# A change to a kernel

A Trainium2 kernel in raw Bass. Each change is traced through the code before it is run; then its result is given, and at the end why.

## The kernel

This version passes the check below. Parts that the changes do not touch are left out, as marked.

~~~python
from contextlib import ExitStack
import concourse.bass as bass
from concourse import mybir
ALU = mybir.AluOpType
ACT = mybir.ActivationFunctionType
AX = mybir.AxisListType.X
F32 = mybir.dt.float32
F32R = mybir.dt.float32r
BF16 = mybir.dt.bfloat16
I32 = mybir.dt.int32
P = 128
B = 8
T = 112
S2 = 375
D = 256
DC = D // P
R = B * T
# ... lines 18 to 27 left out
    def __init__(self, nc, ctx, st, phase, words=ARENA, side="left"):
        self.nc, self.ctx, self.phase, self.words = nc, ctx, phase, words
        self.arena = ctx.enter_context(nc.sbuf_tensor(f"{phase}_arena", [P, words], F32, side=side)) if words else None
        self.banks = st["banks"]
        self.at, self.bank = 0, 0
        self.used = st["semaphores"]
    def sb(self, name, shape, dt=F32):
        size = 1
# ... lines 36 to 50 left out
    def ps(self, name, banks=1):
        first = self.bank
        self.bank += banks
        assert self.bank <= 8
        return self.banks[:, first, :] if banks == 1 else self.banks[:, first:first + banks, :]
    def sem(self, name):
        self.used.append(self.nc.alloc_semaphore(name=f"{self.phase}_{name}"))
        return self.used[-1]
def recycle_semaphores(nc, st, most=90):
# ... lines 60 to 63 left out
def split_product(pe, out, stationary, moving, start, stop):
    (sh, sl), (mh, ml) = stationary, moving
    pe.matmul(out, sh, mh, start=start, stop=False)
    pe.matmul(out, sh, ml, start=False, stop=False)
    return pe.matmul(out, sl, mh, start=False, stop=stop)
def broadcast_rows(ap, rows):
    return bass.AP(tensor=ap.tensor, offset=ap.offset, ap=[[0, rows], *[list(d) for d in ap.ap]])
# ... lines 71 to 76 left out
    def __init__(self, m, st, twice=False):
        st["turn"], st["ahead"], st["powered"] = 1 - st["turn"], self.ROWS, self.ROWS
        self.x, self.half, self.twice = st["x"], st["half"], twice
        self.stats, self.mv, self.ve, self.rstd = st["norms"][st["turn"]]
        self.stats_done, self.mv_done, self.ve_done = m.sem("f_stats_done"), m.sem("f_mv_done"), m.sem("f_ve_done")
# ... lines 82 to 91 left out
    def gather(self, dve, b):
        dve.wait_ge(self.stats_done, b + 1)
        dve.bn_aggr(self.mv[:, b, :], self.stats[:, b, :]).then_inc(self.mv_done, 1)
    def power(self, pool):
        rows = slice(0, self.ROWS)
# ... lines 97 to 99 left out
    def __init__(self, m, st, out, banks, twice=False, affine=None, place=None):
        self.x, self.ident, self.out = st["x"], st["ident"], out
# ... lines 102 to 104 left out
        self.xn = place if place is not None else m.sb("n_xn", [T, B, D])
# ... lines 106 to 120 left out
        rest = slice(self.powered, B)
        pool.wait_ge(self.ve_done, 1)
        pool.tensor_tensor(self.rstd[:, rest], self.ve[:, rest], self.half[:, rest], ALU.pow).then_inc(self.rstd_done, 1)
    def vector_statistics(self, dve):
        for n, b in enumerate(range(self.ahead, B)):
            dve.bn_stats(self.stats[:, b, :], self.x[:, b, :]).then_inc(self.stats_done, 1)
        for n, b in enumerate(range(self.ahead, B)):
            dve.wait_ge(self.stats_done, n + 1)
            dve.bn_aggr(self.mv[:, b, :], self.stats[:, b, :]).then_inc(self.mv_done, 1)
        dve.wait_ge(self.mv_done, B - self.ahead)
        add_epsilon(dve, self.ve[:, self.ahead:B], self.mv[:, self.ahead:B, 1], self.twice).then_inc(self.ve_done, 1)
# ... lines 132 to 139 left out
    def vector_output(self, dve):
        self.vector_rows(dve)
        self.vector_turned(dve)
# ... lines 143 to 162 left out
def narrow_attention(nc, st, phase, io, wq, wk, wv, wo, qb, kb, vb, ob, group=None, mask=None, gate=0, next_twice=False, spare=None):
    x, ident, tg, banks = st["x"], st["ident"], st["tanh_g"], st["banks"]
# ... lines 165 to 187 left out
    ordered = first + [later[n] for n in sorted(later)]
    place = {p: j for j, p in enumerate(ordered)}
# ... lines 190 to 198 left out
        raw = [m.sb(f"raw{u}", [P, DC, S2]) for u in range(2)]
# ... lines 200 to 202 left out
        xs, qm = m.sb("xs", [P, DC, R]), m.sb("qm", [P, DC, 2, R])
# ... lines 204 to 210 left out
        total, inv = m.sb("total", [T, 2, H]), m.sb("inv", [T, 2, H])
# ... lines 212 to 222 left out
        raw_loaded = [m.sem(f"raw_loaded{u}") for u in range(2)]
# ... lines 224 to 227 left out
        w_high = {n: m.sem(f"w_{n}_high") for n in "kv"}
        w_low = {n: m.sem(f"w_{n}_low") for n in "kv"}
# ... lines 230 to 238 left out
        norm = Normalized(m, st, xs, [banks[:, j, :] for j in range(4)])
# ... lines 240 to 500 left out
            def low_weights(n):
                dve.wait_ge(w_high[n], 1)
                dve.tensor_tensor(w_parts[n][1][:], w_raw[n], w_parts[n][0][:].bitcast(F32),
                                  ALU.subtract).then_inc(w_low[n], 1)
# ... lines 505 to 644 left out
def wide_attention(nc, st, phase, xT, io, wq, wk, wv, wo, latent_gb, ctx_gb, gate=0):
    x, ident, tg, headmask, banks = st["x"], st["ident"], st["tanh_g"], st["headmask"], st["banks"]
# ... lines 647 to 649 left out
    INNER, MC, STEPS = wq.shape[1], 8, 8
    PAIRS = STEPS * B
    SCALE = 0.125
    AHEAD, KR, PR = 3, 4, 3
# ... lines 654 to 660 left out
        rest = [("V", g % STEPS, g // STEPS)] if g < PAIRS else []
# ... lines 662 to 670 left out
    ordered = first + [p for keys, rest in steps for p in keys + rest]
    place = {p: j for j, p in enumerate(ordered)}
# ... lines 673 to 679 left out
        xs = [m.rounded(f"x_{k}", [P, DC, R]) for k in ("high", "low")]
# ... lines 681 to 686 left out
        raw = m.sb("raw", [P, DC, S2])
        rows = [m.sb(f"rows{u}", [CR, 3, D]) for u in range(2)]
# ... lines 689 to 693 left out
        negmax, total, inv = (m.sb(n, [T, 4, 2]) for n in ("negmax", "total", "inv"))
# ... lines 695 to 700 left out
        w_high = {n: m.sem(f"w_{n}_high") for n in "kqv"}
        w_low = {n: m.sem(f"w_{n}_low") for n in "kqv"}
        rows_loaded = [m.sem(f"rows_loaded{u}") for u in range(2)]
        small_loaded, cleared, evened = m.sem("small_loaded"), m.sem("cleared"), m.sem("evened")
        x_loaded, g_loaded, tanh_made, ident_made = (m.sem(n) for n in ("x_loaded", "g_loaded", "tanh_made", "ident_made"))
        ctx_high, ctx_low, lat_copied, x_high, x_low = (m.sem(n) for n in (
            "ctx_high", "ctx_low", "lat_copied", "x_high", "x_low"))
# ... lines 708 to 714 left out
        norm = Normalized(m, st, xT, [banks[:, j, :] for j in range(4)], True, latent_gb,
                          late_place[0:T, 0:B * D].rearrange("t (b d) -> t b d", b=B))
# ... lines 717 to 855 left out
            def turn(n):
                for s in range(2):
                    pe.wait_ge(p_ready, 2 * n + s + 1)
                    if n:
                        pe.wait_ge(pt_copied, 2 * n - 1 + s)
                    for c in range(NC):
                        mm = pe.transpose(psT[s][0:SZ, c * T:(c + 1) * T], prob[n % PR][s][:, SZ * c:SZ * c + SZ],
                                          ident[0:T, 0:T])
                    mm.then_inc(t_ready, 1)
# ... lines 865 to 933 left out
            def low_weights(n):
                dve.wait_ge(w_high[n], 1)
                dve.tensor_tensor(w_parts[n][1][:], w_raw[n], w_parts[n][0][:].bitcast(F32),
                                  ALU.subtract).then_inc(w_low[n], 1)
# ... lines 938 to 1076 left out
def single_attention(nc, st, phase, io, wq, wk, wv, gate=1):
    x, ident, tg, banks = st["x"], st["ident"], st["tanh_g"], st["banks"]
    NC = 3
    SCALE = 1.0 / 16
    ctxT, ctx_rows = io["ctxT"], io["ctx"]
    with ExitStack() as ctx:
        m = Memory(nc, ctx, st, phase, words=ARENA)
        mix = m.sb("mix", [P, DC, D])
        xs, qs = (m.sb(n, [P, DC, R]) for n in ("xs", "qs"))
        wqs, wks, wvs, wqT, wkT = (m.sb(n, [P, DC, D]) for n in ("wq", "wk", "wv", "wqT", "wkT"))
        raw = [m.sb(f"raw{b}", [P, DC, S2]) for b in range(B)]
        rows = [m.sb(f"rows{b}", [CR, NC, D]) for b in range(B)]
# ... lines 1089 to 1091 left out
        negmax, total, inv, gain = (m.sb(n, [T, B]) for n in ("negmax", "total", "inv", "gain"))
        psS, psT, psU, psV = ([banks[:, 2 * n + u, :] for u in range(2)] for n in range(4))
        wq_loaded, wk_loaded, wv_loaded = (m.sem(n) for n in ("wq_loaded", "wk_loaded", "wv_loaded"))
        raw_loaded, rows_loaded = ([m.sem(f"{n}{b}") for b in range(B)] for n in ("raw_loaded", "rows_loaded"))
# ... lines 1096 to 1102 left out
        norm = Normalized(m, st, xs, [banks[:, j, :] for j in range(4)])
# ... lines 1104 to 1125 left out
        def _(pe):
# ... lines 1127 to 1144 left out
            def turn(b):
                pe.wait_ge(exp_done, b + 1)
                if b > 1:
                    pe.wait_ge(t_moved, b - 1)
                for c in range(NC):
                    mm = pe.transpose(psT[b % 2][0:CR, c * T:(c + 1) * T], prob[b % 2][:, CR * c:CR * c + CR],
                                      ident[0:T, 0:T])
                mm.then_inc(t_ready, 1)
# ... lines 1153 to 1281 left out
def low_rank_ffn(nc, st, xT, io, gate=4):
# ... lines 1283 to 1285 left out
    with ExitStack() as ctx:
# ... lines 1287 to 1301 left out
        y_ready, y_added = m.sem("y_ready"), m.sem("y_added")
        norm = Normalized(m, st, xT, psA)
# ... lines 1304 to 1321 left out
        def _(pe):
# ... lines 1323 to 1343 left out
            for b in range(B):
                pe.wait_ge(q_copied, b // (B // 2) + 1)
                after(pe, y_added, b - 3)
                pe.matmul(psA[b % 4][0:T, 0:D], qT[:, b * T:(b + 1) * T], v2[:],
                          start=True, stop=True).then_inc(y_ready, 1)
# ... lines 1349 to 1357 left out
        def _(dve):
# ... lines 1359 to 1368 left out
            for b in range(B):
                dve.wait_ge(y_ready, b + 1)
# ... lines 1371 to 1375 left out
def shift_ffn(nc, st, xT, io, gate=5):
    x, tg = st["x"], st["tanh_g"]
    with ExitStack() as ctx:
# ... lines 1379 to 1381 left out
        rest = m.sb("rest", [P, 2, DC])
# ... lines 1383 to 1394 left out
        norm = Normalized(m, st, xT, psA)
# ... lines 1396 to 1408 left out
        def _(dve):
# ... lines 1410 to 1413 left out
            dve.tensor_scalar(rest[:], mu[:], -1.0, 1.0, ALU.mult, ALU.add).then_inc(rest_made, 1)
# ... lines 1415 to 1465 left out
        def _(act):
# ... lines 1467 to 1469 left out
            for b in range(B):
                act.wait_ge(r_ready, b + 1)
# ... lines 1472 to 1480 stand in the diff
        def place(*shape):
            words = 1
            for n in shape:
                words *= n
            view = scratch[0:T, self.at:self.at + words]
            self.at += words
            names = "abcd"[:len(shape)]
            if len(shape) > 1:
                view = view.rearrange(f"t ({' '.join(names)}) -> t {' '.join(names)}", **dict(zip(names, shape)))
# ... lines 1490 to 1496 stand in the diff
        self.one = m.sb("r_one", [T, 2, B, E])
        self.rev, self.before = m.sb("r_rev", [T, B, E]), m.sb("r_before", [T, E, E])
        self.row_at, self.starts = m.sb("r_row_at", [T, size]), m.sb("r_starts", [T, blocks + 2])
# ... lines 1500 to 1503 left out
        self.top, self.itop, self.max, self.sum, self.inv = (m.sb(f"r_{n}", [T, B]) for n in (
            "top", "itop", "max", "sum", "inv"))
        self.best, self.first = m.sb("r_best", [T, 2, B]), m.sb("r_first", [T, 2, B])
# ... lines 1507 to 1513 stand in the diff
        self.lists = m.sb("r_lists", [T, 2 * B, 2, blocks], BF16)
        self.token_f = m.sb("r_token_f", [P, size // P, blocks])
        self.token = m.sb("r_token", [P, size // P, blocks], I32)
# ... lines 1517 to 1527 stand in the diff
    def gpsimd(self, pool):
        E, s = self.E, self.s_consts
# ... lines 1530 to 1555 left out
    def tensor_count(self, pe):
        E = self.E
# ... lines 1558 to 1566 left out
    def tensor_lists(self, pe):
        W = 2 * self.blocks
        for h in range(self.size // P):
            for n in range(2 * B):
                pe.wait_ge(self.s_hot_made, n + 1)
# ... lines 1572 to 1577 stand in the diff
        act.wait_ge(self.s_shifted_done, 1)
        act.activation(self.e, self.shifted, ACT.Exp, scale=CAP).then_inc(self.s_e_done, 1)
    def vector(self, dve):
        E, K, step = self.E, self.blocks, self.s_step
        count = [0]
        def stepped(op):
            op.then_inc(step, 1)
            count[0] += 1
        def settle():
            dve.wait_ge(step, count[0])
# ... lines 1588 to 1593 left out
        dve.tensor_tensor(self.shifted, self.capped, wide(self.max), ALU.subtract).then_inc(self.s_shifted_done, 1)
# ... lines 1595 to 1620 left out
        settle()
        dve.tensor_scalar(self.best, self.best, self.st["tanh_g"][0:T, self.gate:self.gate + 1], None, ALU.mult
# ... lines 1623 to 1630 stand in the diff
        stepped(dve.tensor_tensor(self.before_more, self.before, self.more.unsqueeze(1).to_broadcast([T, E, E]), ALU.mult))
        settle()
# ... lines 1633 to 1647 left out
        dve.tensor_copy(self.expert, self.expert_f).then_inc(self.s_expert_made, 1)
        dve.tensor_copy(self.slot_index, self.slot).then_inc(self.s_slot_made, 1)
# ... lines 1650 to 1658 left out
        stepped(dve.tensor_scalar(self.lists[:, :, 1, :], self.inside, self.t_at, None, ALU.mult))
        settle()
# ... lines 1661 to 1684 stand in the diff
        m = Memory(nc, ctx, st, "f2", words=ARENA - 12 * SLAB - 4 * DC * SIZE - 4 * IC * SIZE)
        up_w = [[m.rounded(f"up{u}_{k}", [P, 2, DC, I]) for k in ("high", "low")] for u in range(2)]
# ... lines 1687 to 1721 stand in the diff
                return [w[:].rearrange("p c d -> p (c d)") for w in down_w[k % 2]]
# ... lines 1723 to 1770 stand in the diff
            low_weights(pool, 0, 0, 4)
            low_weights(pool, 0, 1, 4)
            pool.wait_ge(x_stored, 16)
            pool.wait_ge(norm.turned, 2 * DC)
# ... lines 1775 to 1789 stand in the diff
                                            bass.IndirectOffsetOnAxis(routing.slot_index[:, B * k + b:B * k + b + 1], 0)
                                            ).then_inc(got_loaded[b], 16)
# ... lines 1792 to 1954 stand in the diff
                    if k:
                        dve.wait_ge(added, 2 * b + 1)
                    dve.scalar_tensor_tensor(x[:, b, :], got[:, k, b, :], routing.best[:, k, b:b + 1], x[:, b, :],
                                             ALU.mult, ALU.add).then_inc(added, 1)
# ... lines 1959 to 1967 stand in the diff
                if b + 2 < B:
                    gathered(b + 2)
                returned(b)
                if b:
                    dve.wait_ge(finished, b)
                    follow.row(dve, b - 1)
ROUND = 1.5 * 2.0 ** 23
class QuantizedWeights:
    QUARTERS = 4
    def __init__(self, nc, ctx, st, io):
        self.io = io
        self.HID = HID = io["L3_ffn_w1T"].shape[1]
        self.HC = HID // P
        SLAB = DC * HID
        self.slab = SLAB
        m = Memory(nc, ctx, dict(st, semaphores=[]), "qw", words=3 * SLAB + 3 * HID + 3 * D + P + 44, side="right")
# ... lines 1984 to 1988 left out
        self.total, self.mean, self.scale = (m.sb(n, [P, 2]) for n in ("total", "mean", "scale"))
# ... lines 1990 to 2001 left out
    def scalar(self, act, j):
# ... lines 2003 to 2005 left out
        part = slice(h * self.slab // 2, (h + 1) * self.slab // 2)
# ... lines 2007 to 2012 left out
    def vector(self, dve, ps, tg):
        dve.tensor_reduce(self.total, ps[:, 0:4].rearrange("p (k h) -> p k h", h=2), AX, ALU.add).then_inc(self.step, 1)
        dve.wait_ge(self.step, 1)
        dve.tensor_scalar(self.mean, self.total, 1.0 / (D * self.HID), 1e-5, ALU.mult, ALU.max).then_inc(self.step, 1)
        dve.wait_ge(self.step, 2)
        dve.reciprocal(self.scale, self.mean).then_inc(self.scaled, 1)
        dve.tensor_scalar(self.gained, self.mean[:, 1:2], tg, None, ALU.mult).then_inc(self.step, 1)
# ... lines 2020 to 2023 left out
    def gpsimd(self, pool, j):
        op, piece = j % 3, j // 3
        k, f = piece // self.QUARTERS, piece % self.QUARTERS
        part = slice(f * self.slab // self.QUARTERS, (f + 1) * self.slab // self.QUARTERS)
# ... lines 2028 to 2039 left out
    STEPS = 6 * QUARTERS
def quantized_ffn(nc, st, qw, out, gate=7):
    x, ident = st["x"], st["ident"]
    HID, HC = qw.HID, qw.HC
    q1 = qw.q[0].rearrange("p (c n) -> p c n", c=DC)
    q2 = qw.q[1].rearrange("p (c n) -> p c n", c=HC)
    with ExitStack() as ctx:
        m = Memory(nc, ctx, st, "f3", words=26000)
        norm = Normalized(m, st, None, [], twice=True)
# ... lines 2049 to 2056 left out
        total, negmean, spread, ve, rstd = (m.sb(n, [T, B]) for n in ("total", "negmean", "spread", "ve", "rstd"))
        psU = [m.ps(f"psU{j}", 2) for j in range(2)]
        psX = m.ps("psX")[:, 0:DC * T].rearrange("p (c t) -> p c t", t=T)
        psZ = m.ps("psZ", 2)[:, :, 0:HC // 2 * T].rearrange("p k (c t) -> p k c t", t=T)
        psY = m.ps("psY")
        h_step, h_ready, h_undone, h_whole, h_turned, h_moved, h_diag = (m.sem(n) for n in (
# ... lines 2063 to 2067 left out
        y_ready, y_added, stored = m.sem("y_ready"), m.sem("y_added"), m.sem("stored")
# ... lines 2069 to 2076 left out
        def _(pool):
            def diagonal(place, undo, b, undone, sem, busy):
# ... lines 2079 to 2081 left out
                pool.tensor_scalar(place[b % 2], ident[0:T, 0:T], undo[:, b:b + 1], None, ALU.mult).then_inc(sem, 1)
# ... lines 2083 to 2094 left out
        def _(pe):
            def turn_rows(b):
# ... lines 2097 to 2101 left out
                mm.then_inc(h_turned, 1)
# ... lines 2103 to 2109 left out
            def up(b):
                pe.wait_ge(h_moved, b + 1)
                for f in range(2):
                    for c in range(DC):
                        mm = pe.matmul(psU[b % 2][0:T, f, :], hT[b % 2][:, c, :], q1[:, c, 512 * f:512 * f + 512],
                                       start=False, stop=(c == DC - 1))
                mm.then_inc(u_ready, 1)
            def turn_hidden(b):
                pe.wait_ge(z_whole, b + 1)
                if b:
                    pe.wait_ge(z_moved, b)
                for c in range(HC):
                    mm = pe.transpose(psZ[:, c // (HC // 2), c % (HC // 2), :], z[b % 3][:, c * P:(c + 1) * P],
                                      ident[0:T, 0:T])
                mm.then_inc(z_turned, 1)
            def down(b):
                pe.wait_ge(z_diag, b + 1)
                if b:
                    pe.wait_ge(y_added, b)
                pe.matmul(psY[0:T, 0:D], diag2[b % 2], qw.b2, start=True, stop=False)
                pe.wait_ge(z_moved, b + 1)
                for c in range(HC):
                    mm = pe.matmul(psY[0:T, 0:D], zT[b % 2][:, c, :], q2[:, c, :],
                                   start=False, stop=(c == HC - 1))
                mm.then_inc(y_ready, 1)
# ... lines 2135 to 2151 left out
        def _(act):
# ... lines 2153 to 2161 left out
            def gelu(b):
                act.wait_ge(u_ready, b + 1)
                if b > 2:
                    act.wait_ge(z_turned, b - 2)
                act.activation(z[b % 3], psU[b % 2][0:T, :, :].rearrange("t f n -> t (f n)"), ACT.Gelu,
                               scale=back1[:, b:b + 1], accum_out=total[:, b:b + 1]).then_inc(gelu_done, 1)
# ... lines 2168 to 2204 left out
        def _(dve):
            def rows(b):
# ... lines 2207 to 2270 left out
def flamingo_program(nc, io, out, layers=range(8)):
    with ExitStack() as ctx:
        def sb(name, shape):
            return ctx.enter_context(nc.sbuf_tensor(name, shape, F32))
        st = dict(x=sb("x", [T, B, D]), ident=sb("ident", [P, P]), tanh_g=sb("tanh_g", [P, 8]),
                  headmask=sb("headmask", [P, 8]),
                  banks=ctx.enter_context(nc.psum_tensor("banks", [P, 8, 512], F32)),
# ... lines 2278 to 2280 left out
        xT = sb("xT", [P, DC, R])
# ... lines 2282 to 2317 left out
        elif name in swap:
# ... lines 2319 to 2322 left out
def kernel(**inputs):
# ... lines 2324 to 2329 left out
    io = {name: nc.dram_tensor(f"in_{name}", a.shape, _mybir.dt.from_np(a.dtype), kind="ExternalInput").ap()
# ... lines 2331 to 2335 left out
~~~

## The check

Each version is built for the chip and then run in the instruction-level simulator with its race detector on. The run must end, and the outputs must be finite and agree with the reference within bounds. A version can fail by a data race, a semaphore race, a deadlock, NaN or inf, wrong values, a read of memory that it has not written, or a refusal by the build. The simulator fills memory that was never written with NaN and refuses most reads of bytes that still belong to an earlier tile.

## Change 1, to the kernel above

~~~diff
--- before.py
+++ after.py
@@ -1472,9 +1472,10 @@
                 act.activation(r[:, b, :], psR[b % 4][0:T, 0:D], ACT.Sigmoid).then_inc(r_done, 1)
 CAP = 30.0
 class Assignment:
-    def __init__(self, m, st, xT, wgT, ps, size, blocks, gate=6):
+    def __init__(self, m, st, xT, wgT, ps, size, blocks, late, gate=6):
         self.wgT, self.xT, self.st, self.gate = wgT, xT, st, gate
-        self.size, self.blocks = size, blocks
+        self.size, self.blocks, self.late = size, blocks, late
+        self.spans = (R + size - 1) // size
         self.E = E = wgT.shape[1]
         scratch = xT[:].rearrange("p c r -> p (c r)")
         self.at = 0
@@ -1490,7 +1491,7 @@
             return view
         (self.capped, self.shifted, self.e, self.p, self.eq1, self.w1, self.p2, self.eq2, self.w2,
          self.base) = (place(B, E) for n in range(10))
-        self.over, self.before_more, self.picked = place(E, 3), place(E, E), place(2, B, E)
+        self.over, self.before_more, self.picked = place(E, self.spans - 1), place(E, E), place(2, B, E)
         self.reached, self.inside = place(2 * B, blocks + 1), place(2 * B, blocks)
         assert self.at <= scratch.shape[1]
         self.wg = m.sb("r_wg", [P, DC, E])
@@ -1507,7 +1508,9 @@
         self.more, self.start, self.last = (m.sb(f"r_{n}", [T, E]) for n in ("more", "start", "last"))
         self.slot, self.block_of, self.row = (m.sb(f"r_{n}", [T, 2 * B]) for n in ("slot", "block_of", "row"))
         self.row_b = m.sb("r_row_b", [T, size], BF16)
-        self.last_w, self.last_weight = m.sb("r_last_w", [T, 2, B]), m.sb("r_last_weight", [T, B])
+        self.part = [m.sb(f"r_part{j}", [T, 2 * B], BF16) for j in range(3)]
+        self.remain = [m.sb(f"r_remain{j}", [T, 2 * B]) for j in range(2)]
+        self.weights, self.slot_weight = m.sb("r_weights", [T, 2 * B, 3, late], BF16), m.sb("r_slot_weight", [P, late])
         self.slot_index = m.sb("r_slot_index", [T, 2 * B], I32)
         self.passed, self.expert_f = m.sb("r_passed", [1, blocks, E - 1]), m.sb("r_expert_f", [1, blocks])
         self.expert = m.sb("r_expert", [1, blocks], I32)
@@ -1517,11 +1520,14 @@
         self.psL = ps[0:T, 0:B * E].rearrange("p (b e) -> p b e", e=E)
         self.psC = ps[0:T, B * E:2 * B * E + E]
         self.psT = ps[:, 256:256 + size // P * 2 * blocks]
+        self.psW = ps[:, 384:384 + 3 * late]
         (self.s_loaded, self.s_consts, self.s_l_ready, self.s_capped_done, self.s_shifted_done, self.s_e_done,
          self.s_step, self.s_sel_made, self.s_counted, self.s_expert_made, self.s_hot_made, self.s_listed,
-         self.s_token_made, self.s_slot_made, self.s_weighted) = (m.sem(f"r_{n}") for n in (
+         self.s_token_made, self.s_slot_made, self.s_weighted, self.s_parts_made, self.s_weights_listed,
+         self.s_slot_weighted) = (m.sem(f"r_{n}") for n in (
              "loaded", "consts", "l_ready", "capped_done", "shifted_done", "e_done", "step", "sel_made", "counted",
-             "expert_made", "hot_made", "listed", "token_made", "slot_made", "weighted"))
+             "expert_made", "hot_made", "listed", "token_made", "slot_made", "weighted", "parts_made", "weights_listed",
+             "slot_weighted"))
         self.hot = None
     def sync(self, sp):
         sp.dma_start(self.wg[:], self.wgT.rearrange("(c p) e -> p c e", p=P)).then_inc(self.s_loaded, 16)
@@ -1572,6 +1578,12 @@
                 mm = pe.matmul(self.psT[:, h * W:(h + 1) * W], self.hot[:, n, P * h:P * h + P],
                                self.lists[:, n].rearrange("t s k -> t (s k)"), start=(n == 0), stop=(n == 2 * B - 1))
         mm.then_inc(self.s_listed, 1)
+    def tensor_weights(self, pe):
+        pe.wait_ge(self.s_parts_made, 3)
+        for n in range(2 * B):
+            mm = pe.matmul(self.psW, self.hot[:, n, 0:P], self.weights[:, n].rearrange("t j h -> t (j h)"),
+                           start=(n == 0), stop=(n == 2 * B - 1))
+        mm.then_inc(self.s_weights_listed, 1)
     def scalar(self, act):
         act.wait_ge(self.s_l_ready, 1)
         act.activation(self.capped, self.psL, ACT.Tanh, scale=1.0 / CAP).then_inc(self.s_capped_done, 1)
@@ -1623,8 +1635,8 @@
                           ).then_inc(self.s_weighted, 1)
         dve.wait_ge(self.s_counted, 1)
         total = self.psC[:, B * E:(B + 1) * E]
-        stepped(dve.tensor_tensor(self.over, total.unsqueeze(2).to_broadcast([T, E, 3]),
-                                  self.starts[:, 1:4].unsqueeze(1).to_broadcast([T, E, 3]), ALU.is_gt))
+        stepped(dve.tensor_tensor(self.over, total.unsqueeze(2).to_broadcast([T, E, self.spans - 1]),
+                                  self.starts[:, 1:self.spans].unsqueeze(1).to_broadcast([T, E, self.spans - 1]), ALU.is_gt))
         settle()
         stepped(dve.tensor_reduce(self.more, self.over, AX, ALU.add))
         settle()
@@ -1661,24 +1673,36 @@
         for n in range(2 * B):
             dve.tensor_scalar(self.hot[:, n, :], self.row_b, self.row[:, n:n + 1], None, ALU.is_equal
                               ).then_inc(self.s_hot_made, 1)
-        stepped(dve.tensor_tensor(self.last_w, self.inside[:, :, K - 1].rearrange("t (k b) -> t k b", k=2), self.best,
-                                  ALU.mult))
-        settle()
-        dve.tensor_tensor(self.last_weight, self.last_w[:, 0, :], self.last_w[:, 1, :], ALU.add
-                          ).then_inc(self.s_weighted, 1)
         dve.wait_ge(self.s_listed, 1)
         stepped(dve.tensor_reduce(self.token_f, self.psT.rearrange("p (h s k) -> p h k s", s=2, k=K), AX, ALU.add))
         settle()
         dve.tensor_scalar(self.token, self.token_f, -1.0, 0.0, ALU.add, ALU.max).then_inc(self.s_token_made, 1)
+        whole = self.best.rearrange("t k b -> t (k b)")
+        dve.wait_ge(self.s_weighted, 1)
+        for j in range(3):
+            stepped(dve.tensor_copy(self.part[j], whole))
+            settle()
+            if j < 2:
+                stepped(dve.tensor_tensor(self.remain[j], whole, self.part[j], ALU.subtract))
+                whole = self.remain[j]
+                settle()
+            dve.tensor_tensor(self.weights[:, :, j, :], self.inside[:, :, K - self.late:K],
+                              self.part[j].unsqueeze(2).to_broadcast([T, 2 * B, self.late]), ALU.mult
+                              ).then_inc(self.s_parts_made, 1)
+        dve.wait_ge(self.s_weights_listed, 1)
+        dve.tensor_reduce(self.slot_weight, self.psW.rearrange("p (j h) -> p h j", j=3), AX, ALU.add
+                          ).then_inc(self.s_slot_weighted, 1)
 def sparse_ffn(nc, st, xT, io):
     x, ident = st["x"], st["ident"]
     E, _, I = io["L2_ffn_w1T"].shape
     IC = I // P
-    SIZE = 256
-    HALVES = SIZE // P
+    SIZE = P
     BLOCKS = (2 * R + E * SIZE - 1) // SIZE
-    GROUPS = IC // 2
+    LATE = 2
+    HI = I // 2
+    QC = HI // P
     SLAB = DC * I
+    RING = 5
     rows_dram = nc.dram_tensor("f2_rows", (R, D), F32).ap()
     y_dram = nc.dram_tensor("f2_y", (BLOCKS * SIZE, D), F32).ap()
     with ExitStack() as ctx:
@@ -1687,35 +1711,35 @@
         down_w = [[m.rounded(f"down{u}_{k}", [P, IC, D]) for k in ("high", "low")] for u in range(2)]
         xs = [[m.rounded(f"x{u}_{k}", [P, DC, SIZE]) for k in ("high", "low")] for u in range(2)]
         hs = [[m.rounded(f"h{u}_{k}", [P, IC, SIZE]) for k in ("high", "low")] for u in range(2)]
-        raw_place = m.sb("raw", [P, 3 * SLAB])
-        raw = [raw_place[:, j * SLAB:(j + 1) * SLAB] for j in range(3)]
-        gel_place = m.sb("gel", [P, 4 * 2 * SIZE])
-        gel, gated = ([gel_place[:, (2 * n + j) * 2 * SIZE:(2 * n + j + 1) * 2 * SIZE] for j in range(2)] for n in range(2))
+        raw_place = m.sb("raw", [P, RING * SLAB])
+        raw = [raw_place[:, j * SLAB:(j + 1) * SLAB] for j in range(RING)]
+        gel_place = m.sb("gel", [P, 4 * HI])
+        gel, gated = ([gel_place[:, (2 * n + j) * HI:(2 * n + j + 1) * HI] for j in range(2)] for n in range(2))
         zeros = m.sb("zeros", [P, D])
-        rows_place = m.sb("rows", [P, 4 * HALVES * D])
-        rows, ys = ([rows_place[:, (2 * n + j) * HALVES * D:(2 * n + j + 1) * HALVES * D].rearrange(
-            "p (h d) -> p h d", h=HALVES) for j in range(2)] for n in range(2))
+        rows_place = m.sb("rows", [P, B * D])
+        rows, ys = ([rows_place[:, (2 * n + j) * D:(2 * n + j + 1) * D] for j in range(2)] for n in range(2))
         got = raw_place[0:T, 0:2 * B * D].rearrange("t (k b d) -> t k b d", k=2, b=B)
         xn = rows_place[0:T, :].rearrange("t (b d) -> t b d", b=B)
-        ps1, ps3 = ([m.ps(f"{n}_{j}") for j in range(3)] for n in ("ps1", "ps3"))
+        ps1, ps3, psH = ([m.ps(f"{n}_{j}") for j in range(2)] for n in ("ps1", "ps3", "psH"))
         psX, psY = m.ps("psX"), m.ps("psY")
-        spread = xT[:].rearrange("p c r -> p (c r)").rearrange("p (h r) -> p h r", h=HALVES)
-        back = [ps1[0], ps1[1], ps3[0], ps3[1]]
-        norm = Normalized(m, st, xT, ps1 + ps3[:1], place=xn)
+        spread = xT[:].rearrange("p c r -> p (c r)").rearrange("p (h r) -> p h r", h=LATE)
+        back = ps1 + ps3
+        norm = Normalized(m, st, xT, ps1 + ps3, place=xn)
         follow = Following(m, st)
         st["powered"] = 0
-        routing = Assignment(m, st, xT, io["L2_ffn_wgT"], psY, SIZE, BLOCKS)
-        routing.hot = gel_place[0:T, :].bitcast(BF16).rearrange("t (n s) -> t n s", n=2 * B)
-        raw_loaded, w_high, w_low = ([m.sem(f"{n}{j}") for j in range(3)] for n in ("raw_loaded", "w_high", "w_low"))
+        routing = Assignment(m, st, xT, io["L2_ffn_wgT"], psY, SIZE, BLOCKS, LATE)
+        routing.hot = gel_place[0:T, :].bitcast(BF16)[:, 0:2 * B * SIZE].rearrange("t (n s) -> t n s", n=2 * B)
+        raw_loaded = [m.sem(f"raw_loaded{j}") for j in range(RING)]
+        w_high, w_low = ([m.sem(f"{n}{j}") for j in range(3)] for n in ("w_high", "w_low"))
         rows_loaded, y_stored = ([m.sem(f"{n}{j}") for j in range(2)] for n in ("rows_loaded", "y_stored"))
         got_loaded = [m.sem(f"got_loaded{b}") for b in range(B)]
         x_stored, x_turned, x_high, x_low = (m.sem(n) for n in ("x_stored", "x_turned", "x_high", "x_low"))
         up_ready, gel_done, gated_done = m.sem("up_ready"), m.sem("gel_done"), m.sem("gated_done")
-        h_high, h_low = m.sem("h_high"), m.sem("h_low")
-        y_ready, y_moved, added = m.sem("y_ready"), m.sem("y_moved"), m.sem("added")
+        h_turned, h_high, h_low = m.sem("h_turned"), m.sem("h_high"), m.sem("h_low")
+        y_ready, y_moved, late_moved, added, finished = (m.sem(n) for n in (
+            "y_ready", "y_moved", "late_moved", "added", "finished"))
         zeroed, zeros_stored, placed, spread_made, back_ready = (m.sem(n) for n in (
             "zeroed", "zeros_stored", "placed", "spread_made", "back_ready"))
-        last_moved, finished = m.sem("last_moved"), m.sem("finished")
         block = ctx.enter_context(nc.Block())
         def slab_parts(k, s):
             if s == 2:
@@ -1723,48 +1747,48 @@
             return [w[:, s].rearrange("p c i -> p (c i)") for w in up_w[k % 2]]
         def low_weights(eng, k, s, parts=1):
             high, rest = slab_parts(k, s)
+            whole = raw[(3 * k + s) % RING]
             eng.wait_ge(w_high[s], k + 1)
             for j in range(parts):
                 part = slice(j * SLAB // parts, (j + 1) * SLAB // parts)
-                op = eng.tensor_tensor(rest[:, part], raw[s][:, part], high[:, part].bitcast(F32), ALU.subtract)
+                op = eng.tensor_tensor(rest[:, part], whole[:, part], high[:, part].bitcast(F32), ALU.subtract)
             op.then_inc(w_low[s], 1)
         @block.sync
         def _(sp):
             def load(k, e):
                 for s, z in enumerate(("L2_ffn_w1T", "L2_ffn_w3T", "L2_ffn_w2T")):
-                    if k:
-                        sp.wait_ge(w_low[s], k)
-                    sp.dma_start(raw[s].rearrange("p (c i) -> p c i", c=DC if s < 2 else IC),
+                    n = 3 * k + s
+                    if n >= RING:
+                        sp.wait_ge(w_low[(n - RING) % 3], (n - RING) // 3 + 1)
+                    sp.dma_start(raw[n % RING].rearrange("p (c i) -> p c i", c=DC if s < 2 else IC),
                                  io[z][bass.ds(e, 1)].rearrange("e (c p) i -> p (e c) i", p=P)
-                                 ).then_inc(raw_loaded[s], 16)
+                                 ).then_inc(raw_loaded[n % RING], 16)
             def store(k):
                 sp.wait_ge(y_moved, k + 1)
-                sp.dma_start(y_dram[k * SIZE:(k + 1) * SIZE, :].rearrange("(h p) d -> p h d", p=P), ys[k % 2]
-                             ).then_inc(y_stored[k % 2], 16)
+                sp.dma_start(y_dram[k * SIZE:(k + 1) * SIZE, :], ys[k % 2]).then_inc(y_stored[k % 2], 16)
             routing.sync(sp)
             load(0, 0)
             sp.wait_ge(norm.xn_done, B)
             sp.dma_start(rows_dram.rearrange("(b t) d -> t b d", b=B), xn).then_inc(x_stored, 16)
             sp.wait_ge(zeroed, 1)
-            sp.dma_start(y_dram[(BLOCKS - 1) * SIZE:BLOCKS * SIZE, :].rearrange("(h p) d -> p h d", p=P),
+            sp.dma_start(y_dram[(BLOCKS - LATE) * SIZE:BLOCKS * SIZE, :].rearrange("(h p) d -> p h d", p=P),
                          bass.AP(tensor=zeros.tensor, offset=zeros.offset,
-                                 ap=[list(zeros.ap[0]), [0, HALVES], list(zeros.ap[1])])).then_inc(zeros_stored, 16)
+                                 ap=[list(zeros.ap[0]), [0, LATE], list(zeros.ap[1])])).then_inc(zeros_stored, 16)
             sp.wait_ge(routing.s_expert_made, 1)
-            sp.wait_ge(rows_loaded[0], 16 * HALVES)
-            for k in range(1, BLOCKS + 2):
-                if k < BLOCKS:
-                    load(k, sp.value_load(routing.expert[0:1, k:k + 1], min_val=0, max_val=E - 1))
-                if k > 2:
+            sp.wait_ge(rows_loaded[0], 16)
+            for k in range(1, BLOCKS):
+                load(k, sp.value_load(routing.expert[0:1, k:k + 1], min_val=0, max_val=E - 1))
+                if k > 2 and k - 3 < BLOCKS - LATE:
                     store(k - 3)
+            store(BLOCKS - LATE - 1)
         @block.gpsimd
         def _(pool):
             def gather(k):
                 if k > 1:
                     pool.wait_ge(x_turned, k - 1)
-                for h in range(HALVES):
-                    pool.indirect_dma_start(rows[k % 2][:, h, :], None, rows_dram,
-                                            bass.IndirectOffsetOnAxis(routing.token[:, h, k:k + 1], 0)
-                                            ).then_inc(rows_loaded[k % 2], 16)
+                pool.indirect_dma_start(rows[k % 2], None, rows_dram,
+                                        bass.IndirectOffsetOnAxis(routing.token[:, 0, k:k + 1], 0)
+                                        ).then_inc(rows_loaded[k % 2], 16)
             norm.gpsimd_power(pool)
             routing.gpsimd(pool)
             pool.memset(zeros, 0.0).then_inc(zeroed, 1)
@@ -1775,15 +1799,18 @@
             pool.wait_ge(routing.s_token_made, 1)
             gather(0)
             gather(1)
-            for h in range(HALVES):
+            pool.wait_ge(routing.s_slot_weighted, 1)
+            for h in range(LATE):
                 pool.iota(spread[:, h, :], [[1, R]], base=1, channel_multiplier=0,
                           allow_small_or_imprecise_dtypes=True).then_inc(placed, 1)
-            for k in range(2, BLOCKS):
-                gather(k)
+            for k in range(1, BLOCKS):
+                if k + 1 < BLOCKS:
+                    gather(k + 1)
+                low_weights(pool, k, 2, 4)
             pool.wait_ge(zeros_stored, 16)
             for j in range(2):
                 pool.wait_ge(w_low[j], BLOCKS)
-                pool.wait_ge(y_stored[j], 16 * ((BLOCKS - j) // 2))
+                pool.wait_ge(y_stored[j], 16 * ((BLOCKS - LATE + 1 - j) // 2))
             for b in range(B):
                 for k in range(2):
                     pool.indirect_dma_start(got[:, k, b, :], None, y_dram,
@@ -1792,163 +1819,158 @@
         @block.tensor
         def _(pe):
             def turn(k):
-                pe.wait_ge(rows_loaded[k % 2], 16 * HALVES * (k // 2 + 1))
+                pe.wait_ge(rows_loaded[k % 2], 16 * (k // 2 + 1))
                 if k:
                     pe.wait_ge(x_low, k)
                 for c in range(DC):
-                    for h in range(HALVES):
-                        mm = pe.transpose(psX[:, (HALVES * c + h) * P:(HALVES * c + h + 1) * P],
-                                          rows[k % 2][:, h, c * P:(c + 1) * P], ident[:])
+                    mm = pe.transpose(psX[:, c * P:(c + 1) * P], rows[k % 2][:, c * P:(c + 1) * P], ident[:])
                 mm.then_inc(x_turned, 1)
-            def up(k, g):
-                n = GROUPS * k + g
-                if g == 0:
+            def up(k, j):
+                n = 2 * k + j
+                if j == 0:
                     pe.wait_ge(x_low, k + 1)
-                    pe.wait_ge(w_low[0], k + 1)
-                    pe.wait_ge(w_low[1], k + 1)
-                if n > 2:
-                    pe.wait_ge(gated_done, n - 2)
+                if n > 1:
+                    pe.wait_ge(gated_done, n - 1)
                 for s, ps in enumerate((ps1, ps3)):
-                    for i in range(2):
-                        at = P * (2 * g + i)
-                        for c in range(DC):
-                            mm = split_product(pe, ps[n % 3][:, i * SIZE:(i + 1) * SIZE],
-                                               [w[:, s, c, at:at + P] for w in up_w[k % 2]],
-                                               [z[:, c, :] for z in xs[k % 2]], start=(c == 0), stop=(c == DC - 1))
+                    if j == 0:
+                        pe.wait_ge(w_low[s], k + 1)
+                    for c in range(DC):
+                        mm = split_product(pe, ps[n % 2], [z[:, c, :] for z in xs[k % 2]],
+                                           [w[:, s, c, j * HI:(j + 1) * HI] for w in up_w[k % 2]],
+                                           start=(c == 0), stop=(c == DC - 1))
                 mm.then_inc(up_ready, 1)
-            def down(k, h):
-                pe.wait_ge(h_low, GROUPS * (k + 1))
+            def turn_hidden(n):
+                pe.wait_ge(gated_done, n + 1)
+                if n > 1:
+                    pe.wait_ge(h_low, n - 1)
+                for c in range(QC):
+                    mm = pe.transpose(psH[n % 2][:, c * P:(c + 1) * P], gated[n % 2][:, c * P:(c + 1) * P], ident[:])
+                mm.then_inc(h_turned, 1)
+            def down(k):
+                pe.wait_ge(h_low, 2 * k + 2)
                 pe.wait_ge(w_low[2], k + 1)
-                if h == 0 and k:
+                if k > BLOCKS - LATE:
+                    pe.wait_ge(late_moved, k - (BLOCKS - LATE))
+                elif k:
                     pe.wait_ge(y_moved, k)
-                if h == 0 and not k:
-                    pe.wait_ge(routing.s_token_made, 1)
+                else:
+                    pe.wait_ge(routing.s_slot_weighted, 1)
                 for c in range(IC):
-                    mm = split_product(pe, psY[:, D * h:D * h + D], [z[:, c, P * h:P * h + P] for z in hs[k % 2]],
+                    mm = split_product(pe, psY[:, 0:D], [z[:, c, :] for z in hs[k % 2]],
                                        [w[:, c, :] for w in down_w[k % 2]], start=(c == 0), stop=(c == IC - 1))
-                if h:
-                    mm.then_inc(y_ready, 1)
+                mm.then_inc(y_ready, 1)
             norm.tensor(pe)
             norm.wait(pe)
             routing.tensor_logits(pe)
             routing.tensor_count(pe)
             routing.tensor_lists(pe)
+            routing.tensor_weights(pe)
             turn(0)
             for k in range(BLOCKS):
-                last = k == BLOCKS - 1
-                for g in range(GROUPS):
-                    up(k, g)
-                    if g == 1 and not last:
-                        turn(k + 1)
-                    if g % 2 and k and not last:
-                        down(k - 1, g // 2)
-                    if g in (0, 1) and last:
-                        down(k - 1, g)
-            down(BLOCKS - 1, 0)
-            down(BLOCKS - 1, 1)
-            pe.wait_ge(spread_made, HALVES)
-            pe.wait_ge(gated_done, GROUPS * BLOCKS)
-            pe.wait_ge(last_moved, 1)
+                up(k, 0)
+                if k:
+                    turn_hidden(2 * k - 1)
+                if k + 1 < BLOCKS:
+                    turn(k + 1)
+                up(k, 1)
+                turn_hidden(2 * k)
+                if k:
+                    down(k - 1)
+            turn_hidden(2 * BLOCKS - 1)
+            down(BLOCKS - 1)
+            pe.wait_ge(spread_made, LATE)
+            pe.wait_ge(gated_done, 2 * BLOCKS)
             for b in range(B):
-                for h in range(HALVES):
+                for h in range(LATE):
+                    if b == 0:
+                        pe.wait_ge(late_moved, h + 1)
                     mm = pe.matmul(back[b // 2][0:T, D * (b % 2):D * (b % 2) + D], spread[:, h, b * T:(b + 1) * T],
-                                   ys[(BLOCKS - 1) % 2][:, h, :], start=(h == 0), stop=(h == HALVES - 1))
+                                   ys[(BLOCKS - LATE + h) % 2], start=(h == 0), stop=(h == LATE - 1))
                 if b % 2:
                     mm.then_inc(back_ready, 1)
         @block.scalar
         def _(act):
             def split(k, s):
-                act.wait_ge(raw_loaded[s], 16 * (k + 1))
+                n = 3 * k + s
+                act.wait_ge(raw_loaded[n % RING], 16 * (n // RING + 1))
                 if k > 1:
                     if s < 2:
-                        act.wait_ge(up_ready, GROUPS * (k - 1))
+                        act.wait_ge(up_ready, 2 * (k - 1))
                     else:
                         act.wait_ge(y_ready, k - 1)
-                act.copy(slab_parts(k, s)[0], raw[s]).then_inc(w_high[s], 1)
+                act.copy(slab_parts(k, s)[0], raw[n % RING]).then_inc(w_high[s], 1)
             def high_rows(k):
                 act.wait_ge(x_turned, k + 1)
                 if k > 1:
-                    act.wait_ge(up_ready, GROUPS * (k - 1))
-                act.copy(xs[k % 2][0][:].rearrange("p c s -> p (c s)"), psX).then_inc(x_high, 1)
+                    act.wait_ge(up_ready, 2 * (k - 1))
+                act.copy(xs[k % 2][0][:].rearrange("p c s -> p (c s)"), psX[:, 0:D]).then_inc(x_high, 1)
+            def gelu(n):
+                act.wait_ge(up_ready, n + 1)
+                if n > 1:
+                    act.wait_ge(gated_done, n - 1)
+                act.activation(gel[n % 2], ps1[n % 2], ACT.Gelu).then_inc(gel_done, 1)
+            def high_hidden(n):
+                k, j = n // 2, n % 2
+                act.wait_ge(h_turned, n + 1)
+                if k > 1 and j == 0:
+                    act.wait_ge(y_ready, k - 1)
+                act.copy(hs[k % 2][0][:, QC * j:QC * (j + 1), :].rearrange("p c s -> p (c s)"), psH[n % 2]
+                         ).then_inc(h_high, 1)
+            def move_late(h):
+                k = BLOCKS - LATE + h
+                act.wait_ge(y_ready, k + 1)
+                act.wait_ge(y_stored[k % 2], 16 * (k // 2))
+                act.copy(ys[k % 2], psY[:, 0:D]).then_inc(late_moved, 1)
             split(0, 0)
             split(0, 1)
             routing.scalar(act)
             split(0, 2)
             high_rows(0)
-            def high_hidden(n):
-                k, g = n // GROUPS, n % GROUPS
-                act.wait_ge(gated_done, n + 1)
-                if k > 1 and g == 0:
-                    act.wait_ge(y_ready, k - 1)
-                act.copy(hs[k % 2][0][:, 2 * g:2 * g + 2, :].rearrange("p c s -> p (c s)"), gated[n % 2]
-                         ).then_inc(h_high, 1)
             for k in range(BLOCKS):
-                for g in range(GROUPS):
-                    n = GROUPS * k + g
-                    act.wait_ge(up_ready, n + 1)
-                    if n > 1:
-                        act.wait_ge(gated_done, n - 1)
-                    act.activation(gel[n % 2], ps1[n % 3], ACT.Gelu).then_inc(gel_done, 1)
-                    if n:
-                        high_hidden(n - 1)
-                    if k + 1 < BLOCKS:
-                        if g == 2:
-                            high_rows(k + 1)
-                        if g < 3:
-                            split(k + 1, g)
-            high_hidden(GROUPS * BLOCKS - 1)
-            act.wait_ge(y_ready, BLOCKS)
-            act.wait_ge(y_stored[(BLOCKS - 1) % 2], 16 * ((BLOCKS - 1) // 2))
-            act.copy(ys[(BLOCKS - 1) % 2].rearrange("p h d -> p (h d)"), psY).then_inc(last_moved, 1)
+                more = k + 1 < BLOCKS
+                if more:
+                    split(k + 1, 0)
+                gelu(2 * k)
+                if k:
+                    high_hidden(2 * k - 1)
+                if more:
+                    split(k + 1, 1)
+                    high_rows(k + 1)
+                gelu(2 * k + 1)
+                high_hidden(2 * k)
+                if more:
+                    split(k + 1, 2)
+                else:
+                    move_late(0)
+            high_hidden(2 * BLOCKS - 1)
+            move_late(1)
         @block.vector
         def _(dve):
             def low_rows(k):
                 dve.wait_ge(x_high, k + 1)
                 high, rest = (z[:].rearrange("p c s -> p (c s)") for z in xs[k % 2])
-                dve.tensor_tensor(rest, psX, high.bitcast(F32), ALU.subtract).then_inc(x_low, 1)
+                dve.tensor_tensor(rest, psX[:, 0:D], high.bitcast(F32), ALU.subtract).then_inc(x_low, 1)
             def gate(n):
                 dve.wait_ge(gel_done, n + 1)
                 if n > 1:
-                    dve.wait_ge(h_low, n - 1)
-                dve.tensor_tensor(gated[n % 2], ps3[n % 3], gel[n % 2], ALU.mult).then_inc(gated_done, 1)
+                    dve.wait_ge(h_turned, n - 1)
+                dve.tensor_tensor(gated[n % 2], ps3[n % 2], gel[n % 2], ALU.mult).then_inc(gated_done, 1)
             def low_hidden(n):
-                k, g = n // GROUPS, n % GROUPS
-                high, rest = (z[:, 2 * g:2 * g + 2, :].rearrange("p c s -> p (c s)") for z in hs[k % 2])
+                k, j = n // 2, n % 2
+                high, rest = (z[:, QC * j:QC * (j + 1), :].rearrange("p c s -> p (c s)") for z in hs[k % 2])
                 dve.wait_ge(h_high, n + 1)
-                dve.tensor_tensor(rest, gated[n % 2], high.bitcast(F32), ALU.subtract).then_inc(h_low, 1)
+                dve.tensor_tensor(rest, psH[n % 2], high.bitcast(F32), ALU.subtract).then_inc(h_low, 1)
             def tokens():
-                for h in range(HALVES):
-                    dve.wait_ge(placed, HALVES)
-                    dve.tensor_scalar(spread[:, h, :], spread[:, h, :], routing.token_f[:, h, BLOCKS - 1:BLOCKS], None,
-                                      ALU.is_equal).then_inc(spread_made, 1)
+                dve.wait_ge(placed, LATE)
+                for h in range(LATE):
+                    at = BLOCKS - LATE + h
+                    dve.tensor_scalar(spread[:, h, :], spread[:, h, :], routing.token_f[:, 0, at:at + 1],
+                                      routing.slot_weight[:, h:h + 1], ALU.is_equal, ALU.mult).then_inc(spread_made, 1)
             def move(k):
                 dve.wait_ge(y_ready, k + 1)
                 if k > 1:
                     dve.wait_ge(y_stored[k % 2], 16 * (k // 2))
-                dve.tensor_copy(ys[k % 2].rearrange("p h d -> p (h d)"), psY).then_inc(y_moved, 1)
-            norm.vector_statistics(dve)
-            norm.vector_output(dve)
-            routing.vector(dve)
-            low_weights(dve, 0, 2)
-            low_rows(0)
-            for k in range(BLOCKS):
-                for g in range(GROUPS):
-                    n = GROUPS * k + g
-                    if g == 2 and k == BLOCKS - 1:
-                        move(k - 1)
-                    gate(n)
-                    if n:
-                        low_hidden(n - 1)
-                    if g == 0 and k > 1:
-                        move(k - 2)
-                    if g == 2 and k + 1 < BLOCKS:
-                        low_rows(k + 1)
-                    if g and k + 1 < BLOCKS:
-                        low_weights(dve, k + 1, g - 1)
-                    if g == 3 and k == 1:
-                        tokens()
-            low_hidden(GROUPS * BLOCKS - 1)
-            dve.wait_ge(routing.s_weighted, 2)
+                dve.tensor_copy(ys[k % 2], psY[:, 0:D]).then_inc(y_moved, 1)
             def gathered(b):
                 dve.wait_ge(got_loaded[b], 32)
                 for k in range(2):
@@ -1959,9 +1981,31 @@
             def returned(b):
                 dve.wait_ge(back_ready, b // 2 + 1)
                 dve.wait_ge(added, 2 * b + 2)
-                dve.scalar_tensor_tensor(x[:, b, :], back[b // 2][0:T, D * (b % 2):D * (b % 2) + D],
-                                         routing.last_weight[:, b:b + 1], x[:, b, :], ALU.mult, ALU.add
-                                         ).then_inc(finished, 1)
+                dve.tensor_tensor(x[:, b, :], back[b // 2][0:T, D * (b % 2):D * (b % 2) + D], x[:, b, :], ALU.add
+                                  ).then_inc(finished, 1)
+            norm.vector_statistics(dve)
+            norm.vector_output(dve)
+            routing.vector(dve)
+            low_weights(dve, 0, 2)
+            low_rows(0)
+            for k in range(BLOCKS):
+                more = k + 1 < BLOCKS
+                if more:
+                    low_weights(dve, k + 1, 0)
+                gate(2 * k)
+                if k:
+                    low_hidden(2 * k - 1)
+                if k > 1:
+                    move(k - 2)
+                if k == 1:
+                    tokens()
+                if more:
+                    low_weights(dve, k + 1, 1)
+                    low_rows(k + 1)
+                gate(2 * k + 1)
+                low_hidden(2 * k)
+            low_hidden(2 * BLOCKS - 1)
+            dve.wait_ge(routing.s_weighted, 1)
             gathered(0)
             gathered(1)
             for b in range(B):
~~~

### Trace

1. Hunks in order.
- Assignment gains `late`, `spans`, `part`, `remain`, `weights`, `slot_weight`, `psW` at columns 384.. of its bank, and three semaphores.
- `tensor_weights` is a new PE step.
- `over` widens to `spans - 1`.
- The routing vector code drops `last_w`/`last_weight`. It splits `best` into three bf16 parts and reduces `psW`.
- `sparse_ffn` takes SIZE 128, LATE 2, RING 5 raw slabs, and two banks each for ps1, ps3 and psH. Stationary and moving operands of the up product swap, and hidden rows are transposed.
- Sync, Pool, PE, ACT and DVE loops are re-ordered. `last_moved` becomes `late_moved`, and stores stop at BLOCKS-LATE.

2. Shapes. `act.copy(... psH[n % 2])` copies a 512-wide bank into QC*128 columns, so HI=512, I=1024, IC=8, QC=4, SLAB=2048. E is not printed. `psC` ends at 17E and `psT` begins at 256, so E is at most 15. For E=8, BLOCKS=(1792+1023)//128=21. `psT` then covers 256..298 and `psW` 384..390, which are disjoint.

3. Space. SIZE halves, so xs and hs release 1024+4096=5120 words to the arena. Raw grows by 2*2048=4096. rows_place (2048) and gel_place (2048) keep their sizes. Routing additions are about a hundred words against 1024 spare. The scratch in xT for E=8 is 640+48+64+128+352+336=1568 of 1792, so the assert holds.

4. Does `spans` cover every expert size? An expert receives at most 896 tokens, which is 7 blocks. `starts[:, 1:7]` gives up to 6 more. The bound sum(ceil) is at most (1792+8*127)/128, which floors to 21. How left-out lines fill `starts` and `row` is not visible; the arguments passed are size and blocks.

5. Split weights. `s_weighted` 1 comes from the scaling of `best`. Each `part[j]` is settled before `remain[j]` or `weights` reads it, and `remain[j]` is settled before the next copy. `inside` is 0 or 1, so each bf16 product is exact. PE waits `s_parts_made` 3. `hot[:, n, 0:P]` (112x128) against 6 columns gives [128,6], with start only at n=0. Does it share the bank with a DVE read? The `psT` reduce is settled before the parts are made, and the `psW` reduce waits `s_weights_listed`. `down(0)` waits `s_slot_weighted` before overwriting psY. The bank's earlier groups are finished, so start clearing the whole bank (the Trainium skill's PSUM page) costs nothing.

6. Scratch against iota. Pool writes `spread` over xT after `s_slot_weighted`, hence after all reads of `inside`. `tokens` waits `placed` 2, which also orders `slot_weight`. Its two pointer scalars are both fp32, so they share a dtype, as the Vector engine asks. Empty slots hold token 0 and never equal 1..896.

7. Raw ring. Load n waits for slab n-5: n=5 waits w_low[0]>=1, n=6 w_low[1]>=1, n=7 w_low[2]>=1, n=10 w_low[2]>=2, n=62 w_low[0]>=20. That is exactly the last reader of the slot. `split` waits 16*(n//5+1), which matches: n=5 is the second load of slot 0.

8. Who increments w_low? Index 0 and 1 get Pool at k=0, then DVE; index 2 gets DVE at k=0, then Pool. Can PE's wait w_low[0]>=1 be met by DVE's k=1 increment?
- For index 1, DVE `low_weights(1,1)` follows gate(0), which needs up(0,0), which waited w_low[1]>=1. Ordered.
- For index 2, Pool k=1 needs split(1,2), after high_hidden(0), after up(0,0), which waited x_low>=1. DVE incremented that after w_low[2]. Ordered by the FIFO.
- For index 0, DVE `low_weights(1,0)` precedes gate(0), and load n=3 no longer waits w_low[0]. The remaining chain is Pool low_weights(0,0), then Pool gather(0), rows_loaded[0]>=16, SP load n=3, raw_loaded[3], ACT split(1,0), DVE. Its first link is only the Pool queue order. The skill calls GpSimd FIFO per Q7 core and warns that consecutive Pool instructions are no barrier between cores. Values are safe on any realistic timing, since several waits and a second low_weights stand between; whether the detector accepts the link remains an open risk.

9. End of raw reuse. `got` lies over slots 0 and 1. With 21 blocks their last slabs are n=60 (s=0) and n=61 (s=1), and Pool waits w_low[0] and w_low[1] at 21. Slab 62, which Pool itself reads, lies in slot 2, outside `got`. With E=4 (17 blocks) slab 50 would sit in slot 0 without a wait; E is unseen, so this stays conditional.

10. PE loop, middle trip k=5: up(5,0) waits x_low 6, gated_done 9. turn_hidden(9) waits gated_done 10, h_low 8. turn(6), up(5,1), turn_hidden(10), then down(4) waits h_low 10, w_low[2] 5, y_moved 4. DVE trip 5 does gate(10), low_hidden(9), move(3). move(3) needs y_ready 4 from down(3) in trip 4. ACT trip 5: split(6,0) needs up_ready 10; high_hidden(10) needs y_ready 4; split(6,2) needs y_ready 5 from down(4). Pool low_weights(4,2) follows split(4,2) in ACT trip 3. No cycle.

11. First trip: DVE low_weights(1,0) needs split(1,0), after high_rows(0), which needs turn(0) and gather(0); gather(0) waits `s_token_made`, already passed. Startup proceeds.

12. Buffer reuse. gated[n%2] waits h_turned n-1; psH waits h_low n-1; DVE reads psH only after h_high, so ACT and DVE reads of a bank do not collide. ps1/ps3 wait gated_done n-1. hs waits y_ready k-1, xs waits up_ready 2(k-1), and rows waits x_turned k-1. `hot` over gel is last read by tensor_weights, before up_ready 1.

13. Tail with 21 blocks. Moves and stores cover 0..18; store(18) follows the loop. down(19) waits y_moved 19, down(20) waits late_moved 1. move_late(0) waits y_stored[1]>=144 (nine odd blocks), move_late(1) waits y_stored[0]>=160 (ten even). Pool's waits are 16*10 and 16*9, which agree. Zero rows cover blocks 19 and 20. The back products wait late_moved 1 and 2 and read ys[1], ys[0]. Each bank's pair of groups runs in sequence, and DVE waits for the pair.

14. Layout. The up output is [slot, 512]; transposed chunks land at hs[:, 4j+c, slot], matching down_w's chunk c. Weights are applied once: in `spread` for late blocks, by `best` for gathered ones, whose late rows are zero.

15. Weighing. No deadlock, stale slot or wrong index was found for the likely shapes. The riskiest new access is `got` over the five-slab ring, closed by `pool.wait_ge(w_low[j], BLOCKS)` when BLOCKS=21. The main open possibility is a semaphore race on w_low[0], then a data race if E makes slab ownership differ. A pass is the forecast.

Verdict before the run: it passes the check (chance of passing: 64 in 100).

### Result

The version failed with a semaphore race.

~~~text
SemaphoreRace: DVE (I-13146) increments semaphore 213:f2_w_low0 from 1 to 2 and is not ordered after SP (I-10227)'s wait for it >= 1, which can be met by Pool (I-10651) (incremented it to 1) and also by this update: on hardware the wait may pass after either.
~~~

## Trying a fix

Step 8 found this for index 0: `f2_w_low0` is `w_low[0]`, Pool I-10651 and DVE I-13146 are `low_weights` for k 0 and 1. Each slab's k=1 update must follow a wait on its k=0 increment; the shared helper covers all three indices.

~~~diff
--- before.py
+++ after.py
@@ -1750,4 +1750,6 @@
             whole = raw[(3 * k + s) % RING]
             eng.wait_ge(w_high[s], k + 1)
+            if k == 1:
+                eng.wait_ge(w_low[s], 1)
             for j in range(parts):
                 part = slice(j * SLAB // parts, (j + 1) * SLAB // parts)
~~~

DVE now waits for Pool's increment before raising `w_low[0]` to 2, so its update is ordered after what SP's wait counted. The same wait guards index 1 and Pool's takeover of index 2. The k=0 work never needs k=1 work, so no cycle arises, and no count or space changes. The risks left are a hidden race elsewhere in the reordered loops, or a last slab in the bytes of `got` if E differs from 8. Chance of passing: 81 in 100.

The patched version passed the check.

The pass confirms that `w_low[0]` needed an order between its first two raises; the patched version was not run on a chip. The patch cures that. "Each slab's k=1 update must follow" overstates it: indices 1 and 2 were ordered by step 8's chains, and no run tested their waits alone. "The k=0 work never needs k=1 work" is false: PE issues `down(0)` after `up(1, 0)`; the first raises, for which the patch waits, need none. DVE gives up starting its k=1 subtraction for index 0 before Pool's k=0 one ends.

## Why change 1 failed

Step 8 had the chain and its weak link. The wait at issue is that of load n=5, the only SP wait on index 0 with the value 1.

Before the change, `if k: sp.wait_ge(w_low[s], k)` held slab 0's reload until Pool's raise. After the change, SP issues load n=3 without a wait on `w_low` and before the wait of load n=5. The DVE raise that uses slab 3 is therefore not ordered after that wait, and only Pool's queue order before `gather(0)` links it to Pool's raise. The rule is that an increment which a `>=` wait did not count, and which could also meet it in place of one that it counted, must be ordered after that wait or after the increments that it counted.

On a chip, an early DVE raise would let load n=5 overwrite slot 0 while Pool still reads it. The rules permit that, but the gather and reload lie between, so whether it would happen is unclear (not run).

The trace in hindsight. Step 8 reached the place, called it an open risk, and did not settle it. It put the question to PE's wait and did not name SP's wait in load n=5. It quoted the skill's warning, then declared "Values are safe on any realistic timing". That rests on elapsed time and on no completion wait.

Step 7 closed the ring with "exactly the last reader of the slot". The value 1 matches in number, but it does not identify Pool as the source of the increment. That step should have stayed open until step 8 proved the order.

Step 15 named a semaphore race on `w_low[0]` as the main open possibility, yet it ranked a pass first and called `got` the riskiest new access. The scratch count of step 3, the block bound of step 4 and the store totals of step 13 hold for the assumed E=8. The E=4 ownership worry in step 9 is untouched by the repair, so the patched version has the same `got` code.

To carry over. When a change, such as a deeper buffer ring, removes a wait on a semaphore that two engines raise, take each remaining wait that counts only the first engine's increment. Check that the second engine's increment is still ordered after that wait or after the first engine's increment. Pool issue order before a gather does not prove it.
